# A change to a kernel

A Trainium2 kernel in raw Bass. Each change is traced through the code before it is run; then its result is given, and at the end why.

## The inputs

From the reference program:

~~~python
kernel_name = 'mk_macaron_d1_jaxref_r8_63a2c7'
_drawn_inputs = setup_inputs
def setup_inputs(seed: int=0):
    np.random.seed(seed)
    _w = jnp.asarray
    def _L0_attn_setup():
        import jax, jax.numpy as jnp
        import numpy as np
        HEADS = 16
        DIM_HEAD = 64
        key = jax.random.key(seed)
        ks = jax.random.split(key, 5)
        b, n, dim = (4, 256, 128)
        return {'x': jax.random.normal(ks[0], (b, n, dim), dtype=jnp.float32), 'Wq': jax.random.normal(ks[1], (dim, HEADS * DIM_HEAD), dtype=jnp.float32) * dim ** (-0.5), 'Wkv': jax.random.normal(ks[2], (dim, DIM_HEAD), dtype=jnp.float32) * dim ** (-0.5), 'null_kv': jax.random.normal(ks[3], (DIM_HEAD,), dtype=jnp.float32), 'Wout': jax.random.normal(ks[4], (HEADS * DIM_HEAD, dim), dtype=jnp.float32) * (HEADS * DIM_HEAD) ** (-0.5)}
    _L0_attn_in = _L0_attn_setup()
    def _L0_ffn_setup():
        import jax, jax.numpy as jnp
        import numpy as np
        N_HEADS = 16
        NUM_EXPERTS = 4
        TOP_K = 2
        D_MODEL = 128
        GATE_HID = 128
        key = jax.random.key(seed)
        ks = jax.random.split(key, 12)
        B, T, C, E = (2, 128, D_MODEL, NUM_EXPERTS)
        s = 1.0 / np.sqrt(C)
        return {'hidden_states': jax.random.normal(ks[0], (B, T, C), jnp.float32), 'Wq': jax.random.normal(ks[1], (E, C, C), jnp.float32) * s, 'bq': jnp.zeros((E, C), jnp.float32), 'Wk': jax.random.normal(ks[2], (E, C, C), jnp.float32) * s, 'bk': jnp.zeros((E, C), jnp.float32), 'Wv': jax.random.normal(ks[3], (E, C, C), jnp.float32) * s, 'bv': jnp.zeros((E, C), jnp.float32), 'Wg1': jax.random.normal(ks[4], (C, GATE_HID), jnp.float32) * s, 'bg1': jnp.zeros((GATE_HID,), jnp.float32), 'Wg2': jax.random.normal(ks[5], (GATE_HID, E), jnp.float32) / np.sqrt(GATE_HID), 'bg2': jnp.zeros((E,), jnp.float32), 'Wo': jax.random.normal(ks[6], (C, C), jnp.float32) * s, 'bo': jnp.zeros((C,), jnp.float32)}
    _L0_ffn_in = _L0_ffn_setup()
    _d = {'L0_attn_x': _L0_attn_in['x'], 'L0_attn_Wq': _L0_attn_in['Wq'], 'L0_attn_Wkv': _L0_attn_in['Wkv'], 'L0_attn_null_kv': _L0_attn_in['null_kv'], 'L0_attn_Wout': _L0_attn_in['Wout'], 'L0_ffn_Wq': _L0_ffn_in['Wq'], 'L0_ffn_bq': _L0_ffn_in['bq'], 'L0_ffn_Wk': _L0_ffn_in['Wk'], 'L0_ffn_bk': _L0_ffn_in['bk'], 'L0_ffn_Wv': _L0_ffn_in['Wv'], 'L0_ffn_bv': _L0_ffn_in['bv'], 'L0_ffn_Wg1': _L0_ffn_in['Wg1'], 'L0_ffn_bg1': _L0_ffn_in['bg1'], 'L0_ffn_Wg2': _L0_ffn_in['Wg2'], 'L0_ffn_bg2': _L0_ffn_in['bg2'], 'L0_ffn_Wo': _L0_ffn_in['Wo'], 'L0_ffn_bo': _L0_ffn_in['bo']}
    _x0 = _d['L0_attn_x']
    _d['L0_attn_x'] = jax.random.normal(jax.random.fold_in(jax.random.key(seed), 1), (2, 1024, 128), dtype=_x0.dtype)
    del _x0
    return _d
def setup_inputs(seed=0):
    import zlib
    import numpy as np
    out = dict(_drawn_inputs(seed))
    spreads = {'L0_ffn_bq': (0.0, 0.8),
     'L0_ffn_bk': (0.0, 2.0),
     'L0_ffn_bv': (0.0, 0.1),
     'L0_ffn_bg1': (0.0, 2.0),
     'L0_ffn_bg2': (0.0, 0.8),
     'L0_ffn_bo': (0.0, 0.1)}
    factors = {'L0_ffn_Wg1': 8.0}
    for name, (base, spread) in spreads.items():
        noise = np.random.default_rng([zlib.crc32(name.encode()), seed]).standard_normal(out[name].shape)
        drawn = base * np.exp(spread * noise) if base else spread * noise
        out[name] = jnp.asarray(drawn.astype(out[name].dtype))
    for name, factor in factors.items():
        out[name] = (out[name] * factor).astype(out[name].dtype)
    return out
~~~

## The kernel

This version passes the check below. Parts that the changes do not touch are left out, as marked.

~~~python
from contextlib import ExitStack
import concourse.bass as bass
from concourse import mybir
F32 = mybir.dt.float32
BF16 = mybir.dt.bfloat16
ALU = mybir.AluOpType
ACT = mybir.ActivationFunctionType
AX = mybir.AxisListType.X
P = 128
C = 128
EPS = 1e-5
def build(nc, x_in, a_wq, a_wkv, a_null, a_wout, f_wq, f_bq, f_wk, f_bk, f_wv, f_bv,
          f_wg1, f_bg1, f_wg2, f_bg2, f_wo, f_bo, out):
    B, T, _ = x_in.shape
    NT = T // P
    HALF = 512
    E = f_wq.shape[0]
    FH = 16
    FD = C // FH
    F_SCALE = float(FD) ** -0.5
    UNITS = B * FH
    NB = 4
    SHIFT = 7
    AH, AD = 16, a_wkv.shape[1]
    PAIRS = AH // 2
    A_SCALE = float(AD) ** -0.5
    KEYS = T + 1
    RING = 8
    A_LAG = 4
    MASKED = -1e30
    with ExitStack() as ctx:
        def sb(name, shape, dt=F32):
            return ctx.enter_context(nc.sbuf_tensor(name, shape, dt))
        def sem(name):
            return ctx.enter_context(nc.semaphore(name))
        q_parts_dram = nc.dram_tensor("q_parts_dram", [UNITS, 3, FD, T], BF16)
        k_parts_dram = nc.dram_tensor("k_parts_dram", [UNITS, 3, FD, T], BF16)
        o_dram = nc.dram_tensor("o_dram", [UNITS, FD, 2, 4, HALF], F32)
# ... lines 39 to 80 left out
        ARENA = 159 * 256 + 128
# ... lines 82 to 102 left out
        Q_S_AT = at[0]
        q_s = carve([2, 2, 3, T], BF16)
        a_probs = carve([RING, KEYS + 3])
        PROBS_T_AT = at[0]
# ... lines 107 to 128 left out
        ps = ctx.enter_context(nc.psum_tensor("ps", [P, 8, HALF], F32))
        EXP_BANK = [0, 1, 2] * 5 + [1]
        MAX_BANK = [3, 5]
        PV_BANK = 7
        S_BANK = [3, 0]
        GATE_BANK = [6, 1]
        T_BANK = [5, 6]
# ... lines 136 to 151 left out
        pv_bank_free = sem("pv_bank_free")
# ... lines 153 to 207 left out
        o_loaded = [sem(f"o_loaded_{b}") for b in range(B)]
        den_ready = sem("den_ready")
        den_rec = sem("den_rec")
        on_ready = [sem(f"on_ready_{b}") for b in range(B)]
        y_done = sem("y_done")
        x_ready = sem("x_ready")
        out_stored = sem("out_stored")
        N_W = 14
        STEPS = [(qh, hh, 4 * qh + k) for qh in range(2) for hh in range(2) for k in range(4)]
        NS = len(STEPS)
        USES = [[(k, min(4, qt + 1 - k)) for k in range(0, qt + 1, 4)] for _, _, qt in STEPS]
        FIRST_USE = [sum(len(USES[s]) for s in range(t)) for t in range(NS)]
        Q_STEPS = (0, 3)
        V1_STEPS = range(A_LAG + 1, A_LAG + 5)
        P0_STEPS = (9, 10)
        Y_STEPS = (11, 12)
        V0_STEPS = range(9 + A_LAG, 11 + A_LAG)
        def q_turn(pg, first, h):
            return (2 if first else 4 * pg + 1) + h
        N_USES = sum(len(v) for v in USES)
        HB = FH // NB + 1
        TB = 2 * NT
        block = ctx.enter_context(nc.Block())
        @block.sync
        def _(sp):
            for b in range(B):
                sp.dma_start(x[:, b * NT:(b + 1) * NT, :], x_in[b].rearrange("(t p) c -> p t c", p=P)).then_inc(x_loaded[b], 16)
            for k, w in enumerate((f_wq, f_wk, f_wv)):
                sp.dma_start(w_experts[:, :, k, :], w.rearrange("e c d -> c e d")).then_inc(w_loaded, 16)
            sp.dma_start(w_experts[:, :, 3, :], f_bv.unsqueeze(0).broadcast_to([P, E, C])).then_inc(w_loaded, 16)
            with nc.allow_non_contiguous_dma(reason="biases onto partitions"):
# ... lines 239 to 251 left out
            def store_parts(f, b):
                for i, part_ready in enumerate((part1_ready, part2_ready, part3_ready)):
                    sp.wait_ge(part_ready, 4 * f + 4)
                    for k, dram in enumerate((q_parts_dram, k_parts_dram)):
                        sp.dma_start(dram.ap()[b * FH:(b + 1) * FH, i],
                                     parts[:, k, i, :]).then_inc(parts_stored, 16)
            def load_stacks(g, u, ul, first):
                if not first:
                    sp.wait_ge(scores_done, TB * u - TB * (NB - 1))
# ... lines 261 to 267 left out
            def store_o(g, u, ul):
                sp.wait_ge(o_ready, u + 1)
                for q in range(4):
                    sp.dma_start(o_dram.ap()[bass.ds(ul, 1), :, :, q, :].rearrange("u d k c -> (u d k) c"),
                                 o_unit[32 * q:32 * q + 2 * FD, g % 2, :]).then_inc(o_stored[g % 2], 16)
            def max_rows_in(g, u):
                sp.wait_ge(max_T_ready, u + 1)
                for part in range(2):
                    for blk in range(4):
                        sp.dma_start(
                            q_stack[96 + part:97 + part, g, :].rearrange("p (t b c) -> p t b c", t=NT, b=4)[:, :, blk, :],
                            max_T[32 * blk + NT * part:32 * blk + NT * part + NT, :]).then_inc(max_rows, 16)
            def ffn(ph):
                for b in range(B):
                    store_parts(ph * B + b, b)
                    sp.wait_ge(parts_stored, 96 * (B * ph + b + 1))
                    if b == 0:
                        sp.wait_ge(stacks_clear, 5 * ph + 4)
                        for g in range(NB):
                            load_stacks(g, ph * UNITS + g, g, ph == 0)
                max_rows_in(0, ph * UNITS)
                def load_o(b, u0, u1, stored):
                    for par in range(2):
                        sp.wait_ge(o_stored[par], 32 * UNITS * ph + 64 * ((stored + 1 - par) // 2))
                    sp.dma_start(o_all[(u0 - b * FH) * FD:(u1 - b * FH) * FD, b].rearrange("p k a t -> p (k a t)"),
                                 o_dram.ap()[u0:u1].rearrange("u d k q c -> (u d) (k q c)")).then_inc(o_loaded[b], 16)
                def body(ul, first, last):
                    for g in range(NB):
                        u = ph * UNITS + ul + g
                        if not (last and g == NB - 1):
                            max_rows_in((g + 1) % NB, u + 1)
                        if isinstance(ul, int) and ul == HB * NB and g == 0:
                            load_o(0, 0, FH, ul - 1)
                        if last and g == 1:
                            load_o(1, FH, UNITS - NB, ul)
                        if not (first and g == 0):
                            store_o((g - 1) % NB, u - 1, ul + g - 1)
                        if not last:
                            load_stacks(g, u + NB, ul + g + NB, False)
                body(0, True, False)
                with sp.Fori(1, HB) as i:
                    body(i * NB, False, False)
                for i in range(HB, UNITS // NB):
                    body(i * NB, False, i == UNITS // NB - 1)
                store_o(NB - 1, (ph + 1) * UNITS - 1, UNITS - 1)
                load_o(1, UNITS - NB, UNITS, UNITS)
            def load_wq(par, pg, pl):
                if not isinstance(pg, int) or pg >= 2:
                    sp.wait_ge(proj_done, 2 * pg - 2)
                sp.dma_start(wq_pair[:, par, :], a_wq[:, bass.ds(pl * 2 * AD, 2 * AD)]).then_inc(wq_loaded[par], 16)
# ... lines 318 to 326 left out
            def attention():
                for k in range(2):
                    load_wq(k, k, k)
                build_q_s(0, 0)
                def body(b, pl, last):
                    for k in range(2):
                        pg = b * PAIRS + pl + k
                        if not (last and k == 1):
                            build_q_s((k + 1) % 2, pg + 1)
                        if not last:
                            nxt = pl + k + 2
                            load_wq(k, pg + 2, nxt % PAIRS if isinstance(nxt, int) else nxt)
                for b in range(B):
                    body(b, 0, False)
                    with sp.Fori(1, PAIRS // 2 - 1) as i:
                        body(b, i * 2, False)
                    body(b, PAIRS - 2, b == B - 1)
# ... lines 344 to 351 left out
        def _(pool):
# ... lines 353 to 361 left out
            def wait(semaphore, value):
                pool.wait_ge(semaphore, value)
                pool.sem_inc(pool_waited, 1)
# ... lines 365 to 389 left out
            def clear_stacks(ph):
                if ph:
                    pool.wait_ge(a_scores, NS * PAIRS * B)
                nc.gpsimd.memset(q_stack[:, :, :], 0.0).then_inc(stacks_clear, 1)
                nc.gpsimd.memset(k_stack[:, :, :], 0.0).then_inc(stacks_clear, 1)
                nc.gpsimd.memset(v_unit[:, :, :, :], 0.0).then_inc(stacks_clear, 1)
                pool.wait_ge(stacks_clear, 5 * ph + 3)
                nc.gpsimd.memset(k_stack[96:98, :, :], 1.0).then_inc(stacks_clear, 1)
                pool.wait_ge(stacks_clear, 5 * ph + 4)
                nc.gpsimd.memset(v_unit[:, :, :, 1:2 * FD:2], 1.0).then_inc(stacks_clear, 1)
                pool.wait_ge(stacks_clear, 5 * ph + 5)
            def ffn(ph):
                clear_stacks(ph)
                if ph == 0:
                    pool.wait_ge(aw_loaded, 16 * 5)
                    for h in range(2):
                        nc.gpsimd.tensor_copy(null_sel[h * AD:(h + 1) * AD, h:h + (PAIRS - 1) * (AH + 2) + 1:AH + 2],
                                              null_col[h * AD:(h + 1) * AD, :].broadcast_to([AD, PAIRS])).then_inc(const_ready, 1)
                        pool.wait_ge(const_ready, 10 + h)
                for b in range(B):
                    split(ph * B + b)
                    if b == 0:
                        pool.wait_ge(part3_ready, 4 * (ph * B + 1))
                        pool.wait_ge(v_ready, 2 * (ph * B + 1))
                        for g in range(NB - 1):
                            prepare(g, ph * UNITS + g, g, ph == 0)
                pool.wait_ge(part3_ready, 4 * B * (ph + 1))
                pool.wait_ge(v_ready, 2 * B * (ph + 1))
                def sums():
                    pool.wait_ge(o_loaded[0], 16 * (ph + 1))
                    for g in range(2):
                        s = slice(g * HALF, (g + 1) * HALF)
                        for kind, total in ((1, den), (0, num)):
                            nc.gpsimd.tensor_tensor(total[:, 0, s], o_all[:, 0, kind, 0, s], o_all[:, 0, kind, 1, s],
                                                    ALU.add).then_inc(den_ready, 1)
                    pool.wait_ge(den_ready, 4 * (ph + 1))
                def body(ul, last):
                    for g in range(NB):
                        if not last or g == 0:
                            prepare((g - 1) % NB, ph * UNITS + ul + g - 1 + NB, ul + g - 1 + NB, False)
                        if isinstance(ul, int) and ul == HB * NB and g == 1:
                            sums()
                body(0, False)
                with pool.Fori(1, HB) as i:
                    body(i * NB, False)
                for i in range(HB, UNITS // NB):
                    body(i * NB, i == UNITS // NB - 1)
                for g in range(2):
                    s = slice(g * HALF, (g + 1) * HALF)
                    pool.wait_ge(den_rec, 2 * ph + g + 1)
                    nc.gpsimd.tensor_tensor(num[:, 0, s], num[:, 0, s], den[:, 0, s], ALU.mult).then_inc(on_ready[0], 1)
            def q_third(pg, h):
                s = slice(h * HALF, (h + 1) * HALF)
                wait(q2_ready, 2 * pg + h + 1)
                nc.gpsimd.tensor_tensor(q_part[:, 2, s], q_rest[:, s], q_part[:, 1, s], ALU.subtract).then_inc(q3_ready, 1)
                wait(q3_ready, 2 * pg + h + 1)
            def normalize(pg, t):
                n = 1 + (STEPS[t][2] + 1) * P
                wait(a_rsum_ready, NS * pg + t + 1)
                nc.gpsimd.tensor_scalar(a_probs[:, t % RING, 1:n], a_probs[:, t % RING, 1:n], a_rsum[:, t:t + 1], 1.0,
                                        ALU.mult, ALU.mult).then_inc(a_normed, 1)
                wait(a_normed, NS * pg + t + 1)
            def attention():
                for h in range(2):
                    q_third(0, h)
                def body(pg, last):
                    for k in range(2):
                        for t in range(NS):
                            normalize(pg + k, t)
                            if t - 1 in Q_STEPS and not (last and k == 1):
                                q_third(pg + k + 1, Q_STEPS.index(t - 1))
                with pool.Fori(0, B * PAIRS // 2 - 1) as i:
                    body(i * 2, False)
                body(B * PAIRS - 2, True)
            ffn(0)
            attention()
            ffn(1)
        @block.scalar
        def _(act):
            act.wait_ge(eps_ready, 1)
            act.sem_inc(probs_ready, TB)
            def norm_std(n, b):
                act.wait_ge(mv_ready, n + 1)
                nc.scalar.activation(rstd[:, b * NT:(b + 1) * NT], mean_var[:, b * NT:(b + 1) * NT, 1], ACT.Sqrt,
                                     bias=eps_col[:, 0:1]).then_inc(std_ready, 1)
            def norm_T(n, b, bank=0):
                for h in range(2):
                    act.wait_ge(xT_done, 2 * n + h + 1)
                    nc.scalar.activation(xnT[:, b, h * HALF:(h + 1) * HALF], ps[:, bank + h, :], ACT.Copy,
                                         accum_out=tok_sum[:, b, h:h + 1]).then_inc(xnT_ready, 1)
            def hidden(f):
                act.wait_ge(hid_done, f + 1)
                nc.scalar.activation(hid[:, :], ps[:, GATE_BANK[f % 2], 0:1].to_broadcast([P, P]), ACT.Relu, bias=bg1[:, 0:1],
                                     scale=1.0 / T).then_inc(hid_ready, 1)
            def gate_exp(f):
                act.wait_ge(gexp_in, f + 1)
                nc.scalar.activation(g_s[:, 1, :], g_s[:, 0, :], ACT.Exp).then_inc(gexp_out, 1)
# ... lines 487 to 497 left out
            def wait(semaphore, value):
                act.wait_ge(semaphore, value)
                act.sem_inc(act_waited, 1)
            def values_out(b):
                act.wait_ge(av_done, b + 1)
                nc.scalar.activation(av[:, b, :, :].rearrange("p t d -> p (t d)"), ps[:, 4, :], ACT.Copy).then_inc(av_ready, 1)
            def key_part(b, k):
# ... lines 505 to 510 left out
                else:
                    act.wait_ge(k3_ready, b + 1)
                    nc.scalar.activation(k_a[0:AD, b, 0:KEYS], kvf[0:AD, 0:KEYS], ACT.Copy).then_inc(keys_ready, 1)
            def q_first(pg, par, h):
                if h == 0 and (not isinstance(pg, int) or pg >= 1):
                    act.wait_ge(q_s_loaded[1 - par], 48 * (pg - 1 - (1 - par)) + 96)
                act.wait_ge(proj_done, 2 * pg + h + 1)
                nc.scalar.activation(q_part[:, 0, h * HALF:(h + 1) * HALF], ps[:, PV_BANK, :], ACT.Copy,
                                     scale=A_SCALE).then_inc(q1_ready, 1)
            def q_second(pg, h, k):
                act.wait_ge(pv_bank_free, k + 1)
                nc.scalar.activation(q_part[:, 1, h * HALF:(h + 1) * HALF], q_rest[:, h * HALF:(h + 1) * HALF],
                                     ACT.Copy).then_inc(q2_ready, 1)
            def a_exps(pg, t):
                qh, hh, qt = STEPS[t]
                n = 1 + (qt + 1) * P
                act.wait_ge(a_max, NS * pg + t + 1)
                if t >= RING or not isinstance(pg, int) or pg >= 1:
                    before, pair = (t - RING, pg) if t >= RING else (NS + t - RING, pg - 1)
                    use = FIRST_USE[before] + len(USES[before]) - 1
                    act.wait_ge(tr_done[use % 2], N_USES // 2 * pair + use // 2 + 1)
                nc.scalar.activation(a_probs[:, t % RING, 0:n],
                                     ps[:, S_BANK[t % 2]:S_BANK[t % 2] + (n + HALF - 1) // HALF, :].rearrange("p a b -> p (a b)")[:, 0:n],
                                     ACT.Exp, bias=a_neg_max[:, t:t + 1], accum_out=a_sum[:, t:t + 1]).then_inc(a_exp, 1)
            def a_evac(pg, t):
                qh, hh, qt = STEPS[t]
                for k, (kt, m) in enumerate(USES[t]):
                    use = FIRST_USE[t] + k
                    if use % 2 == 1:
                        act.wait_ge(tr_done[1], N_USES // 2 * pg + use // 2 + 1)
                        nc.scalar.activation(probs_T[qh][:, hh, kt:kt + m, (qt % 4) * P:(qt % 4 + 1) * P],
                                             ps[:, T_BANK[1], 0:m * P].rearrange("p (k q) -> p k q", q=P), ACT.Copy).then_inc(evac_act, 1)
            def p0_evac(b, h, bank):
                act.wait_ge(p0T_done, 2 * b + h + 1)
                if b and h == 0:
                    act.wait_ge(ay_done, 2 * b)
                nc.scalar.activation(p0_T[:, h * HALF:(h + 1) * HALF], ps[0:AH, bank, :], ACT.Copy).then_inc(p0T_ready, 1)
            def attention():
                norm_std(B, 0)
                norm_T(B, 0, 5)
                q_first(0, 0, 0)
                values_out(0)
                key_part(0, 0)
                q_second(0, 0, 0)
                q_first(0, 0, 1)
                key_part(0, 1)
                q_second(0, 1, 1)
                key_part(0, 2)
                for b in range(1, B):
                    norm_std(B + b, b)
                    norm_T(B + b, b, 5)
                    values_out(b)
                    for k in range(3):
                        key_part(b, k)
                act.wait_ge(null_done, 1)
                nc.scalar.activation(null_out[:, :], ps[0:AH, 5, 0:C], ACT.Copy).then_inc(null_ready, 1)
                def body(b, pl, switch, first, last):
                    for k in range(2):
                        pg = b * PAIRS + pl + k
                        turn = switch and k == 0
                        for t in range(NS):
                            if t >= A_LAG:
                                a_evac(pg, t - A_LAG)
                            elif not (first and k == 0):
                                a_evac(pg - 1, NS + t - A_LAG)
                            if turn and t - 1 in P0_STEPS:
                                p0_evac(b - 1, P0_STEPS.index(t - 1), PV_BANK)
                            if t - 1 in Q_STEPS and not (last and k == 1):
                                q_first(pg + 1, (k + 1) % 2, Q_STEPS.index(t - 1))
                            a_exps(pg, t)
                            if t - 1 in Q_STEPS and not (last and k == 1):
                                h = Q_STEPS.index(t - 1)
                                q_second(pg + 1, h, q_turn(pg, first and k == 0, h))
                for b in range(B):
                    body(b, 0, b > 0, b == 0, False)
                    with act.Fori(1, PAIRS // 2 - 1) as i:
                        body(b, i * 2, False, False, False)
                    body(b, PAIRS - 2, False, False, b == B - 1)
                for t in range(NS - A_LAG, NS):
                    a_evac(B * PAIRS - 1, t)
                norm_std(2 * B, 0)
                norm_T(2 * B, 0, 5)
                for h in range(2):
                    p0_evac(B - 1, h, 2 + h)
                hidden(B)
                gate_exp(B)
                split(B)
            def evacuate(g, u):
                act.wait_ge(pv_done, NT // 2 * u + NT // 2)
                act.wait_ge(o_stored[g % 2], 32 * (u - g % 2))
                nc.scalar.activation(o_unit[:, g % 2, :], ps[:, PV_BANK, :], ACT.Copy).then_inc(o_ready, 1)
            def exps(g, u, first):
                for t in range(TB):
                    act.wait_ge(scores_done, TB * u + t + 1)
# ... lines 605 to 609 left out
            def ffn(ph):
                if ph == 0:
                    norm_std(0, 0)
                    norm_std(1, 1)
                    norm_T(0, 0)
                    hidden(0)
                    gate_exp(0)
                else:
                    norm_std(2 * B + 1, 1)
                norm_T(2 * ph * B + 1, 1)
                hidden(ph * B + 1)
                if ph == 0:
                    split(0)
                gate_exp(ph * B + 1)
                split(ph * B + 1)
                def body(ul, first):
                    for g in range(NB):
                        exps(g, ph * UNITS + ul + g, first and g == 0)
                body(0, True)
                with act.Fori(1, UNITS // NB) as i:
                    body(i * NB, False)
                evacuate(NB - 1, ph * UNITS + UNITS - 1)
# ... lines 632 to 635 left out
        def _(dve):
            made = [0]
            def link(ins):
                made[0] += 1
                ins.then_inc(dve_link, 1)
                dve.wait_ge(dve_link, made[0])
            nc.vector.memset(eps_col[:, :], EPS).then_inc(eps_ready, 1)
            dve.sem_inc(max_read, 2)
            def norm(n, b):
                if n < B:
                    dve.wait_ge(x_loaded[b], 16)
                else:
                    dve.wait_ge(x_ready, 2 * (n - B) + 2)
                for t in range(b * NT, (b + 1) * NT):
                    ins = nc.vector.bn_stats(stats[:, t, :], x[:, t, :])
                link(ins)
                for t in range(b * NT, (b + 1) * NT):
                    ins = nc.vector.bn_aggr(mean_var[:, t, :], stats[:, t, :])
                ins.then_inc(mv_ready, 1)
                dve.wait_ge(std_ready, n + 1)
                if n:
                    dve.wait_ge(xT_done, 2 * n)
                link(nc.vector.reciprocal(rstd[:, b * NT:(b + 1) * NT], rstd[:, b * NT:(b + 1) * NT]))
                for t in range(b * NT, (b + 1) * NT):
                    ins = nc.vector.tensor_scalar(xn[:, t % NT, :], x[:, t, :], mean_var[:, t, 0:1], rstd[:, t:t + 1],
                                                  ALU.subtract, ALU.mult)
                    if t % 4 == 3:
                        ins.then_inc(xn_ready, 1)
# ... lines 664 to 730 left out
            def recip_0(ph, g):
                dve.wait_ge(den_ready, 4 * (ph + 1))
                s = slice(g * HALF, (g + 1) * HALF)
                nc.vector.reciprocal(den[:, 0, s], den[:, 0, s]).then_inc(den_rec, 1)
            def normalize_1(ph, g):
                dve.wait_ge(o_loaded[1], 32 * (ph + 1))
                s = slice(g * HALF, (g + 1) * HALF)
                link(nc.vector.tensor_tensor(den[:, 1, s], o_all[:, 1, 1, 0, s], o_all[:, 1, 1, 1, s], ALU.add))
                nc.vector.tensor_tensor(num[:, 1, s], o_all[:, 1, 0, 0, s], o_all[:, 1, 0, 1, s], ALU.add)
                link(nc.vector.reciprocal(den[:, 1, s], den[:, 1, s]))
                nc.vector.tensor_tensor(num[:, 1, s], num[:, 1, s], den[:, 1, s], ALU.mult).then_inc(on_ready[1], 1)
            def finish(f, b):
                for g in range(2):
# ... lines 744 to 746 left out
                    if 2 * n + g:
                        dve.wait_ge(x_ready, 2 * n + g)
                    nc.vector.tensor_tensor(ytmp[:, :, :], ps[:, g, :].rearrange("p (t c) -> p t c", c=C),
                                            bo[:, :].unsqueeze(1).broadcast_to([P, 4, C]), ALU.add).then_inc(dve_link, 1)
                    made[0] += 1
                    dve.wait_ge(dve_link, made[0])
                    nc.vector.scalar_tensor_tensor(xs, ytmp[:, :, :], 0.5, xs, ALU.mult, ALU.add).then_inc(x_ready, 1)
            def keys_in(b):
                if b:
                    dve.wait_ge(keys_ready, b)
                for h in range(2):
                    dve.wait_ge(kv_done, 2 * b + h + 1)
                    ins = nc.vector.tensor_copy(kvf[:, 1 + h * HALF:1 + (h + 1) * HALF], ps[:, 2 + h, :])
                nc.vector.tensor_copy(kvf[:, 0:1], null_col[:, :]).then_inc(kvf_ready, 1)
            def keys_rest(b):
                dve.wait_ge(k_split, 2 * b + 1)
                nc.vector.tensor_tensor(kvr[:, 0:KEYS], kvf[:, 0:KEYS], k_b[:, b, 0:KEYS], ALU.subtract).then_inc(kvr_ready, 1)
                dve.wait_ge(k_split, 2 * b + 2)
                nc.vector.tensor_tensor(k_b[0:AD, b, 0:KEYS], kvr[0:AD, 0:KEYS], k_a[0:AD, b, 0:KEYS], ALU.subtract).then_inc(k3_ready, 1)
            def q_rests(pg, h):
                if h == 0 and (not isinstance(pg, int) or pg >= 1):
                    dve.wait_ge(q3_ready, 2 * pg)
                dve.wait_ge(q1_ready, 2 * pg + h + 1)
                s = slice(h * HALF, (h + 1) * HALF)
                nc.vector.scalar_tensor_tensor(q_rest[:, s], ps[:, PV_BANK, :], A_SCALE, q_part[:, 0, s], ALU.mult,
                                               ALU.subtract).then_inc(pv_bank_free, 1)
            def a_maximum(pg, t):
                n = 1 + (STEPS[t][2] + 1) * P
                dve.wait_ge(a_scores, NS * pg + t + 1)
                nc.vector.tensor_reduce(a_neg_max[:, t:t + 1],
                                        ps[:, S_BANK[t % 2]:S_BANK[t % 2] + (n + HALF - 1) // HALF, :].rearrange("p a b -> p (a b)")[:, 0:n],
                                        AX, ALU.max, negate=True).then_inc(a_max, 1)
            def a_recip(pg, b, pl, t):
                qh, hh, qt = STEPS[t]
                dve.wait_ge(a_exp, NS * pg + t + 1)
                nc.vector.reciprocal(a_rsum[:, t:t + 1], a_sum[:, t:t + 1]).then_inc(a_rsum_ready, 1)
                dve.wait_ge(a_rsum_ready, NS * pg + t + 1)
                nc.vector.tensor_tensor(p0[:, b, qt, bass.ds(2 * pl + hh, 1)], a_probs[:, t % RING, 0:1], a_rsum[:, t:t + 1],
                                        ALU.mult).then_inc(p0_ready, 1)
            def a_evac(pg, t):
                qh, hh, qt = STEPS[t]
                for k, (kt, m) in enumerate(USES[t]):
                    use = FIRST_USE[t] + k
                    if use % 2 == 0:
                        dve.wait_ge(tr_done[0], N_USES // 2 * pg + use // 2 + 1)
                        nc.vector.tensor_copy(probs_T[qh][:, hh, kt:kt + m, (qt % 4) * P:(qt % 4 + 1) * P],
                                              ps[:, T_BANK[0], 0:m * P].rearrange("p (k q) -> p k q", q=P)).then_inc(evac_dve, 1)
            def o_evac(pg, pl, qh):
                dve.wait_ge(apv_done, 2 * pg + qh + 1)
                nc.vector.tensor_scalar(o_T[:, bass.ds(pl, 1), qh * HALF:(qh + 1) * HALF].rearrange("p a b -> p (a b)"),
                                        ps[:, PV_BANK, :], 1.0, None, ALU.mult).then_inc(pv_bank_free, 1)
            def add_out(b, g, bank):
                dve.wait_ge(ay_done, 2 * b + g + 1)
                xs = x[:, b * NT + 4 * g:b * NT + 4 * g + 4, :].rearrange("p t c -> p (t c)")
                nc.vector.tensor_tensor(xs, ps[:, bank, :], xs, ALU.add).then_inc(x_ready, 1)
            def attention():
                keys_rest(0)
                for b in range(1, B):
                    norm(B + b, b)
                    keys_in(b)
                    keys_rest(b)
                def body(b, pl, switch, first, last):
                    for k in range(2):
                        pg = b * PAIRS + pl + k
                        turn = switch and k == 0
                        before = (b - 1, PAIRS - 1) if turn else (b, pl + k - 1)
                        for t in range(NS):
                            a_maximum(pg, t)
                            if t >= A_LAG:
                                a_evac(pg, t - A_LAG)
                            elif not (first and k == 0):
                                a_evac(pg - 1, NS + t - A_LAG)
                            if t >= 2:
                                a_recip(pg, b, pl + k, t - 2)
                            elif not (first and k == 0):
                                a_recip(pg - 1, *before, NS + t - 2)
                            if t - 1 in Q_STEPS and not (last and k == 1):
                                q_rests(pg + 1, Q_STEPS.index(t - 1))
                            if t - 1 == V1_STEPS[-1] and not (first and k == 0):
                                o_evac(pg - 1, before[1], 1)
                            if turn and t - 1 in Y_STEPS:
                                add_out(b - 1, Y_STEPS.index(t - 1), PV_BANK)
                            if t - 1 == V0_STEPS[-1]:
                                o_evac(pg, pl + k, 0)
                for b in range(B):
                    body(b, 0, b > 0, b == 0, False)
                    with dve.Fori(1, PAIRS // 2 - 1) as i:
                        body(b, i * 2, False, False, False)
                    body(b, PAIRS - 2, False, False, b == B - 1)
                pg = B * PAIRS - 1
                for t in range(NS - 2, NS):
                    a_recip(pg, B - 1, PAIRS - 1, t)
                for t in range(NS - A_LAG, NS):
                    a_evac(pg, t)
                norm(2 * B, 0)
                o_evac(pg, PAIRS - 1, 1)
                gating(B, 0)
                add_out(B - 1, 0, 0)
                project(B, 0)
                add_out(B - 1, 1, 1)
            def ffn(ph):
                if ph == 0:
                    norm(0, 0)
                norm(2 * ph * B + 1, 1)
                if ph == 0:
                    gating(0, 0)
                    project(0, 0)
                gating(ph * B + 1, 1)
                project(ph * B + 1, 1)
                with dve.Fori(0, HB) as i:
                    for g in range(NB):
                        maxima(g, ph * UNITS + i * NB + g)
                for i in range(HB, UNITS // NB):
                    for g in range(NB):
                        maxima(g, ph * UNITS + i * NB + g)
                    if i < HB + 2:
                        recip_0(ph, i - HB)
                finish(ph * B, 0)
                if ph == 0:
                    norm(B, 0)
                normalize_1(ph, 0)
                if ph == 0:
                    q_rests(0, 0)
                    keys_in(0)
                normalize_1(ph, 1)
                if ph == 0:
                    q_rests(0, 1)
                finish(ph * B + 1, 1)
# ... lines 875 to 878 left out
        def _(pe):
            pe.wait_ge(const_ready, 5)
            pe.wait_ge(w_loaded, 16 * 12)
            def norm_T(n, b, bank=0):
                for h in range(2):
                    pe.wait_ge(xn_ready, 2 * n + h + 1)
                    for t in range(4):
                        ins = nc.tensor.transpose(ps[:, bank + h, t * P:(t + 1) * P], xn[:, 4 * h + t, :], ident[:, :])
                    ins.then_inc(xT_done, 1)
            def gates(n, f, b):
                pe.wait_ge(xnT_ready, 2 * n + 2)
                for h in range(2):
                    ins = nc.tensor.matmul(ps[:, GATE_BANK[b], 0:1], wg1[:, :], tok_sum[:, b, h:h + 1], start=h == 0, stop=h == 1)
                ins.then_inc(hid_done, 1)
                pe.wait_ge(hid_ready, f + 1)
                nc.tensor.matmul(ps[:, GATE_BANK[b], 8:8 + E], hid[:, :], wg2[:, :], start=True, stop=True).then_inc(logits_done, 1)
            def project(f, b):
                pe.wait_ge(mix_ready, f + 1)
# ... lines 897 to 899 left out
                for c in range(4):
                    nc.tensor.matmul(ps[:, 2 + c, :], w_mix[:, b, c // 2, :], xnT[:, b, (c % 2) * HALF:(c % 2 + 1) * HALF],
                                     start=True, stop=True).then_inc(qk_done, 1)
                for g in range(2):
                    for t in range(4):
# ... lines 905 to 938 left out
            LAG = 2
# ... lines 940 to 953 left out
            def finish(ph, b):
                for g in range(2):
                    pe.wait_ge(on_ready[b], 2 * ph + g + 1)
                    for t in range(4):
                        ins = nc.tensor.matmul(ps[:, g, t * C:(t + 1) * C], num[:, b, (4 * g + t) * P:(4 * g + t + 1) * P],
                                               wo[:, :], start=True, stop=True)
                    ins.then_inc(y_done, 1)
# ... lines 961 to 972 left out
            def queries(pg, k, b, par, h):
                if h == 0:
                    pe.wait_ge(wq_loaded[par], 8 * (pg - par) + 16)
                if not isinstance(pg, int) or k > 0:
                    pe.wait_ge(pv_bank_free, k)
                nc.tensor.matmul(ps[:, PV_BANK, :], wq_pair[:, par, :], xnT[:, b, h * HALF:(h + 1) * HALF],
                                 start=True, stop=True).then_inc(proj_done, 1)
# ... lines 980 to 997 left out
            def a_transposes(pg, t):
                qh, hh, qt = STEPS[t]
                pe.wait_ge(a_normed, NS * pg + t + 1)
                for k, (kt, m) in enumerate(USES[t]):
                    use = FIRST_USE[t] + k
                    if use >= 2 or not isinstance(pg, int) or pg >= 1:
                        pe.wait_ge(evac_act if use % 2 else evac_dve, N_USES // 2 * pg + use // 2)
                    for j in range(m):
                        ins = nc.tensor.transpose(ps[:, T_BANK[use % 2], j * P:(j + 1) * P],
                                                  a_probs[:, t % RING, 1 + (kt + j) * P:1 + (kt + j + 1) * P], ident[:, :])
                    ins.then_inc(tr_done[use % 2], 1)
            def a_values(pg, b, qh, k0, part):
                nk = 4 * (qh + 1)
                if part == 0:
                    last = [s for s in range(NS) if STEPS[s][0] == qh][-1]
                    done = (FIRST_USE[last] + len(USES[last])) // 2
                    pe.wait_ge(evac_dve, N_USES // 2 * pg + done)
                    pe.wait_ge(evac_act, N_USES // 2 * pg + done)
                    pe.wait_ge(pv_bank_free, k0)
                for kt in (2 * part, 2 * part + 1):
                    q0 = max(0, kt - 4 * qh) * P
                    for hh in range(2):
                        ins = nc.tensor.matmul(ps[hh * AD:(hh + 1) * AD, PV_BANK, q0:HALF], av[:, b, kt, :],
                                               probs_T[qh][:, hh, kt, q0:HALF], start=kt == 0, stop=kt == nk - 1)
                if kt == nk - 1:
                    ins.then_inc(apv_done, 1)
            def p0_transposes(b, h, bank):
                if h == 0:
                    pe.wait_ge(p0_ready, NS * PAIRS * (b + 1))
                for t in range(4):
                    ins = nc.tensor.transpose(ps[0:AH, bank, t * P:(t + 1) * P], p0[:, b, 4 * h + t, :], ident[:, :])
                ins.then_inc(p0T_done, 1)
            def outputs(b, g, bank):
                for t in range(4):
                    tok = slice((4 * g + t) * P, (4 * g + t + 1) * P)
                    for p in range(PAIRS):
                        nc.tensor.matmul(ps[:, bank, t * C:(t + 1) * C], o_T[:, p, tok], wout[:, p, :], start=p == 0, stop=False)
                    ins = nc.tensor.matmul(ps[:, bank, t * C:(t + 1) * C], p0_T[:, tok], null_out[:, :], start=False, stop=True)
                ins.then_inc(ay_done, 1)
            def attention():
# ... lines 1038 to 1041 left out
                pe.wait_ge(xnT_ready, 2 * 2 * B)
                for p in range(PAIRS):
                    ins = nc.tensor.matmul(ps[0:AH, 5, 0:C], null_sel[:, p * AH:(p + 1) * AH], wout[:, p, :],
                                           start=p == 0, stop=p == PAIRS - 1)
                ins.then_inc(null_done, 1)
                pe.wait_ge(keys_ready, B)
                pe.wait_ge(av_ready, B)
                pe.wait_ge(null_ready, 1)
                def body(b, pl, switch, first, last):
                    for k in range(2):
                        pg = b * PAIRS + pl + k
                        turn = switch and k == 0
                        bb = b - 1 if turn else b
                        bn = b + 1 if isinstance(pl, int) and pl + k == PAIRS - 1 else b
                        no_q = last and k == 1
                        for t in range(NS):
                            a_score_tile(pg, b, k, t)
                            if t >= A_LAG:
                                a_transposes(pg, t - A_LAG)
                            elif not (first and k == 0):
                                a_transposes(pg - 1, NS + t - A_LAG)
                            if t in Q_STEPS and not no_q:
                                h = Q_STEPS.index(t)
                                queries(pg + 1, q_turn(pg, first and k == 0, h), bn, (k + 1) % 2, h)
                            if t in V1_STEPS and not (first and k == 0):
                                a_values(pg - 1, bb, 1, 4 * pg + (1 if no_q else 3), V1_STEPS.index(t))
                            if turn and t in P0_STEPS:
                                h = P0_STEPS.index(t)
                                if h == 0:
                                    pe.wait_ge(pv_bank_free, 4 * pg + 4)
                                else:
                                    pe.wait_ge(p0T_ready, 2 * (b - 1) + 1)
                                p0_transposes(b - 1, h, PV_BANK)
                            if turn and t in Y_STEPS:
                                g = Y_STEPS.index(t)
                                if g == 0:
                                    pe.wait_ge(p0T_ready, 2 * b)
                                else:
                                    pe.wait_ge(x_ready, 2 * B + 2 * b - 1)
                                outputs(b - 1, g, PV_BANK)
                            if t in V0_STEPS:
                                if turn and t == V0_STEPS[0]:
                                    pe.wait_ge(x_ready, 2 * B + 2 * b)
                                a_values(pg, b, 0, 4 * pg + (2 if no_q else 4), V0_STEPS.index(t))
                for b in range(B):
                    body(b, 0, b > 0, b == 0, False)
                    with pe.Fori(1, PAIRS // 2 - 1) as i:
                        body(b, i * 2, False, False, False)
                    body(b, PAIRS - 2, False, False, b == B - 1)
                pg = B * PAIRS - 1
                for t in range(NS - A_LAG, NS):
                    a_transposes(pg, t)
                for part in range(4):
                    a_values(pg, B - 1, 1, 4 * pg + 3, part)
                norm_T(2 * B, 0, 5)
                pe.wait_ge(a_exp, NS * (pg + 1))
                for h in range(2):
                    p0_transposes(B - 1, h, 2 + h)
                gates(2 * B, B, 0)
                pe.wait_ge(p0T_ready, 2 * B)
                pe.wait_ge(pv_bank_free, 4 * (pg + 1))
                outputs(B - 1, 0, 0)
                project(B, 0)
                outputs(B - 1, 1, 1)
            def ffn(ph):
                if ph == 0:
                    norm_T(0, 0)
                    gates(0, 0, 0)
                norm_T(2 * ph * B + 1, 1)
                gates(2 * ph * B + 1, ph * B + 1, 1)
                if ph == 0:
                    project(0, 0)
                project(ph * B + 1, 1)
                pe.wait_ge(qkf_ready, 4 * B * (ph + 1))
                pe.wait_ge(v_ready, 2 * B * (ph + 1))
                u0 = ph * UNITS
                for t in range(NT):
                    max_tile(0, u0, t)
                for t in range(SHIFT):
                    max_tile(1, u0 + 1, t)
                for g in range(NB):
                    unit(g, u0 + g, g == 0, NB)
                with pe.Fori(1, UNITS // NB - 1) as i:
                    for g in range(NB):
                        unit(g, i * NB + (u0 + g), False, NB)
                for g in range(NB):
                    unit(g, u0 + UNITS - NB + g, False, NB - 1 - g)
                values(NB - 1, u0 + UNITS - 1, NT // 2 - 1)
                finish(ph, 0)
                if ph == 0:
                    norm_T(B, 0, 5)
                    pe.wait_ge(xnT_ready, 2 * B + 2)
                    queries(0, 0, 0, 0, 0)
                    keys(0)
                    queries(0, 1, 0, 0, 1)
                finish(ph, 1)
# ... lines 1138 to 1140 left out
_INS = ["L0_attn_x", "L0_attn_Wq", "L0_attn_Wkv", "L0_attn_null_kv", "L0_attn_Wout", "L0_ffn_Wq", "L0_ffn_bq", "L0_ffn_Wk",
        "L0_ffn_bk", "L0_ffn_Wv", "L0_ffn_bv", "L0_ffn_Wg1", "L0_ffn_bg1", "L0_ffn_Wg2", "L0_ffn_bg2", "L0_ffn_Wo", "L0_ffn_bo"]
def kernel(**inputs):
# ... lines 1144 to 1149 left out
    for name in _INS:
        a = _np.ascontiguousarray(inputs[name])
        arrays[f"in_{name}"] = a
        args.append(nc.dram_tensor(f"in_{name}", a.shape, _mybir.dt.from_np(a.dtype), kind="ExternalInput").ap())
    x_shape = inputs["L0_attn_x"].shape
    args.append(nc.dram_tensor("out_0", x_shape, _mybir.dt.float32, kind="ExternalOutput").ap())
# ... lines 1156 to 1159 left out
~~~

## The check

Each version is built for the chip and then run in the instruction-level simulator with its race detector on. The run must end, and the outputs must be finite and agree with the reference within bounds. A version can fail by a data race, a semaphore race, a deadlock, NaN or inf, wrong values, a read of memory that it has not written, or a refusal by the build. The simulator fills memory that was never written with NaN and refuses most reads of bytes that still belong to an earlier tile.

## Change 1, to the kernel above

~~~diff
--- before.py
+++ after.py
@@ -217,13 +217,14 @@
         NS = len(STEPS)
         USES = [[(k, min(4, qt + 1 - k)) for k in range(0, qt + 1, 4)] for _, _, qt in STEPS]
         FIRST_USE = [sum(len(USES[s]) for s in range(t)) for t in range(NS)]
-        Q_STEPS = (0, 3)
+        V0_STEPS = (0, 1)
         V1_STEPS = range(A_LAG + 1, A_LAG + 5)
         P0_STEPS = (9, 10)
         Y_STEPS = (11, 12)
-        V0_STEPS = range(9 + A_LAG, 11 + A_LAG)
-        def q_turn(pg, first, h):
-            return (2 if first else 4 * pg + 1) + h
+        def q_steps(turn):
+            return (3, 13 if turn else 10)
+        def q_uses(pg, first, h):
+            return 2 + h if first else 4 * pg + 1 + 2 * h
         N_USES = sum(len(v) for v in USES)
         HB = FH // NB + 1
         TB = 2 * NT
@@ -452,15 +453,18 @@
             def attention():
                 for h in range(2):
                     q_third(0, h)
-                def body(pg, last):
+                def body(pg, switch, last):
                     for k in range(2):
+                        q = q_steps(switch and k == 0)
                         for t in range(NS):
                             normalize(pg + k, t)
-                            if t - 1 in Q_STEPS and not (last and k == 1):
-                                q_third(pg + k + 1, Q_STEPS.index(t - 1))
-                with pool.Fori(0, B * PAIRS // 2 - 1) as i:
-                    body(i * 2, False)
-                body(B * PAIRS - 2, True)
+                            if t - 1 in q and not (last and k == 1):
+                                q_third(pg + k + 1, q.index(t - 1))
+                for b in range(B):
+                    body(b * PAIRS, b > 0, False)
+                    with pool.Fori(1, PAIRS // 2 - 1) as i:
+                        body(i * 2 + b * PAIRS, False, False)
+                    body(b * PAIRS + PAIRS - 2, False, b == B - 1)
             ffn(0)
             attention()
             ffn(1)
@@ -568,6 +572,7 @@
                     for k in range(2):
                         pg = b * PAIRS + pl + k
                         turn = switch and k == 0
+                        q = q_steps(turn)
                         for t in range(NS):
                             if t >= A_LAG:
                                 a_evac(pg, t - A_LAG)
@@ -575,12 +580,12 @@
                                 a_evac(pg - 1, NS + t - A_LAG)
                             if turn and t - 1 in P0_STEPS:
                                 p0_evac(b - 1, P0_STEPS.index(t - 1), PV_BANK)
-                            if t - 1 in Q_STEPS and not (last and k == 1):
-                                q_first(pg + 1, (k + 1) % 2, Q_STEPS.index(t - 1))
+                            if t - 1 in q and not (last and k == 1):
+                                q_first(pg + 1, (k + 1) % 2, q.index(t - 1))
                             a_exps(pg, t)
-                            if t - 1 in Q_STEPS and not (last and k == 1):
-                                h = Q_STEPS.index(t - 1)
-                                q_second(pg + 1, h, q_turn(pg, first and k == 0, h))
+                            if t - 1 in q and not (last and k == 1):
+                                h = q.index(t - 1)
+                                q_second(pg + 1, h, q_uses(pg, first and k == 0, h))
                 for b in range(B):
                     body(b, 0, b > 0, b == 0, False)
                     with act.Fori(1, PAIRS // 2 - 1) as i:
@@ -809,6 +814,7 @@
                     for k in range(2):
                         pg = b * PAIRS + pl + k
                         turn = switch and k == 0
+                        q = q_steps(turn)
                         before = (b - 1, PAIRS - 1) if turn else (b, pl + k - 1)
                         for t in range(NS):
                             a_maximum(pg, t)
@@ -820,14 +826,14 @@
                                 a_recip(pg, b, pl + k, t - 2)
                             elif not (first and k == 0):
                                 a_recip(pg - 1, *before, NS + t - 2)
-                            if t - 1 in Q_STEPS and not (last and k == 1):
-                                q_rests(pg + 1, Q_STEPS.index(t - 1))
+                            if t - 1 == V0_STEPS[-1] and not (first and k == 0):
+                                o_evac(pg - 1, before[1], 0)
+                            if t - 1 in q and not (last and k == 1):
+                                q_rests(pg + 1, q.index(t - 1))
                             if t - 1 == V1_STEPS[-1] and not (first and k == 0):
                                 o_evac(pg - 1, before[1], 1)
                             if turn and t - 1 in Y_STEPS:
                                 add_out(b - 1, Y_STEPS.index(t - 1), PV_BANK)
-                            if t - 1 == V0_STEPS[-1]:
-                                o_evac(pg, pl + k, 0)
                 for b in range(B):
                     body(b, 0, b > 0, b == 0, False)
                     with dve.Fori(1, PAIRS // 2 - 1) as i:
@@ -836,6 +842,7 @@
                 pg = B * PAIRS - 1
                 for t in range(NS - 2, NS):
                     a_recip(pg, B - 1, PAIRS - 1, t)
+                o_evac(pg, PAIRS - 1, 0)
                 for t in range(NS - A_LAG, NS):
                     a_evac(pg, t)
                 norm(2 * B, 0)
@@ -1051,6 +1058,7 @@
                     for k in range(2):
                         pg = b * PAIRS + pl + k
                         turn = switch and k == 0
+                        q = q_steps(turn)
                         bb = b - 1 if turn else b
                         bn = b + 1 if isinstance(pl, int) and pl + k == PAIRS - 1 else b
                         no_q = last and k == 1
@@ -1060,15 +1068,19 @@
                                 a_transposes(pg, t - A_LAG)
                             elif not (first and k == 0):
                                 a_transposes(pg - 1, NS + t - A_LAG)
-                            if t in Q_STEPS and not no_q:
-                                h = Q_STEPS.index(t)
-                                queries(pg + 1, q_turn(pg, first and k == 0, h), bn, (k + 1) % 2, h)
+                            if t in V0_STEPS and not (first and k == 0):
+                                a_values(pg - 1, bb, 0, 4 * pg, V0_STEPS.index(t))
+                            if t in q and not no_q:
+                                h = q.index(t)
+                                if turn and h == 1:
+                                    pe.wait_ge(x_ready, 2 * B + 2 * b)
+                                queries(pg + 1, q_uses(pg, first and k == 0, h), bn, (k + 1) % 2, h)
                             if t in V1_STEPS and not (first and k == 0):
-                                a_values(pg - 1, bb, 1, 4 * pg + (1 if no_q else 3), V1_STEPS.index(t))
+                                a_values(pg - 1, bb, 1, 4 * pg + (1 if no_q else 2), V1_STEPS.index(t))
                             if turn and t in P0_STEPS:
                                 h = P0_STEPS.index(t)
                                 if h == 0:
-                                    pe.wait_ge(pv_bank_free, 4 * pg + 4)
+                                    pe.wait_ge(pv_bank_free, 4 * pg + 3)
                                 else:
                                     pe.wait_ge(p0T_ready, 2 * (b - 1) + 1)
                                 p0_transposes(b - 1, h, PV_BANK)
@@ -1079,16 +1091,14 @@
                                 else:
                                     pe.wait_ge(x_ready, 2 * B + 2 * b - 1)
                                 outputs(b - 1, g, PV_BANK)
-                            if t in V0_STEPS:
-                                if turn and t == V0_STEPS[0]:
-                                    pe.wait_ge(x_ready, 2 * B + 2 * b)
-                                a_values(pg, b, 0, 4 * pg + (2 if no_q else 4), V0_STEPS.index(t))
                 for b in range(B):
                     body(b, 0, b > 0, b == 0, False)
                     with pe.Fori(1, PAIRS // 2 - 1) as i:
                         body(b, i * 2, False, False, False)
                     body(b, PAIRS - 2, False, False, b == B - 1)
                 pg = B * PAIRS - 1
+                for part in range(2):
+                    a_values(pg, B - 1, 0, 4 * pg + 2, part)
                 for t in range(NS - A_LAG, NS):
                     a_transposes(pg, t)
                 for part in range(4):
~~~

### Trace

1. Hunks in order.
   - Constants: `V0_STEPS` becomes (0, 1). `q_steps(turn)` gives (3, 10) or (3, 13). `q_uses` replaces `q_turn` as the `pv_bank_free` count.
   - Pool: `body(pg, switch, last)`, run once per batch, with `q_third` at the new steps.
   - ACT: `q_first` and `q_second` at the new steps (q_part, PV_BANK 7).
   - DVE: `o_evac(pg - 1, before[1], 0)` at t=2, `q_rests` at the new steps, and the last `o_evac(pg, PAIRS - 1, 0)` after the loop.
   - PE: `a_values(pg - 1, bb, 0, ...)` at t=0,1, queries at the new steps, an `x_ready` wait before the turn's second query, V1 count `4 * pg + 2`, P0 count `4 * pg + 3`, and a trailing V0.

2. Do the `pv_bank_free` counts match the order of bank 7 uses?
   - ffn(0) leaves 2 (`q_rests(0, 0)` and `q_rests(0, 1)`).
   - pg=0: queries wait for 2 and 3, leaving 4.
   - pg=1: V0(0) waits `4 * pg` = 4, query h0 waits 5, V1 waits 6, query h1 waits 7, leaving 8.
   - pg=7: 28, 29, 30, 31, leaving 32.
   - pg=8 (turn): V0 32, h0 33, V1 34, P0 waits `4 * pg + 3` = 35, h1 35 after the outputs, leaving 36.
   - pg=15, no queries: V0 60, V1 61. The tail waits 62 for V0 and 63 for V1, and `outputs` waits 64.
   - DVE increments in the same order: t=2, t=4, t=9, t=11 (or 14). Every count matches.

3. Can a bank 7 read be overtaken? ACT reads it in `q_first`. DVE's `q_rests` waits `q1_ready` before reading and then increments `pv_bank_free`, so the next PE write follows both reads. On the turn, P0 is read by ACT at t=10 and 11, and Y0 waits `p0T_ready, 2 * b`. Y1 waits `x_ready` 2B+2b-1 = 5. The moved query h1 waits `x_ready, 2 * B + 2 * b` = 6, which is the second `add_out`. That line keeps the query off the output sums.

4. Does delayed V0 still find its probabilities? `a_values(pg - 1, bb, 0, ...)` reads `probs_T[0]` at PE t=0,1. The next write there is the evacuation of step 0 of pg, which waits `tr_done` from transposes issued at PE t=4. TensorE matmuls start and complete in program order (the Trainium skill's TensorE page), so that `tr_done` covers the V0 reads. Part 0 waits both evacuation counts, with done = (7+1)//2 = 4 for qh=0. `bb` is b-1 on the turn, so `av` is the right batch.

5. Is `o_T` complete for `outputs(b - 1)`? At pg=8, DVE writes pair `before[1]` = 7, half 0 at t=2 and half 1 at t=9. PE waits for 35 before P0, and outputs follow. Pair 0 of batch 1 is overwritten only at pg=9, t=2, after `apv_done` of matmuls queued behind the outputs. In the loops `before[1]` is `pl + k - 1`, a form already used for half 1. The new operands are existing buffers with existing shapes.

6. Tail: after its loop DVE runs `a_recip` 14 and 15, then `o_evac(15, 7, 0)`, which waits `apv_done` 31. PE issues V0 directly after its loop, needing evacuations of steps 0 to 7 only, all made inside the loop. DVE then evacuates steps 12 to 15, which PE transposes next. No cycle there.

7. Query splits, ordinary pair. PE h1 at t=10, ACT and DVE at t=11, and Pool calls `q_third` after `normalize(pg, 11)`. That waits for `a_recip(pg, 11)`, which DVE issues at its t=13 of the same pair. DVE's `a_maximum(pg, 13)` needs only the current pair's scores. So `q3_ready` of the next pair arrives before the pair ends. At h0, Pool's `normalize(pg, 4)` needs DVE t=6, and neither PE t=5 nor t=6 needs `q_third`. Both close.

8. Query splits, turn pair pg=8 with k=0. `q_steps(True)` is (3, 13), so Pool reaches `q_third(9, 1)` at t=14, but the code puts `normalize(pg + k, t)` first. `normalize(8, 14)` does `wait(a_rsum_ready, NS * pg + t + 1)` = 143. Who makes the 143rd increment? DVE `a_recip(8, 14)`. In the loop `a_recip` runs on t-2, so t=14 of pair 8 comes at t=0 of pg=9, by `a_recip(pg - 1, *before, NS + t - 2)`. Ahead of it in the same DVE iteration stands `a_maximum(9, 0)`, with `a_scores, NS * pg + t + 1` = 145. The first score tile of pair 9 must therefore be finished before Pool may make the third part of pair 9's second half.

9. Does that score tile need the second half? `a_score_tile` and `build_q_s` are partly left out, so their waits cannot be quoted. Tile 0 is qt=0, whose columns lie in half 0, so a load by halves would avoid the cycle.
   - The printed `q_s_loaded[1 - par]` wait of `48 * (pg - 1 - (1 - par)) + 96` shows six DMAs per pair on one semaphore per parity.
   - If half of them were awaited separately, 48 could be reached by a mix of increments from both halves. The DMA page says an intermediate value does not tell which bytes have landed, unless sync separates the halves.
   - `q_s` is [2, 2, 3, T] and the parts were previously finished at steps 0 and 3, long before the pair ended, which suits whole-T loads: two heads by three slots.
   A wait for all 96 is the likely reading, though not a printed one.

10. With whole loads the ring at the first turn is: Pool `normalize(8, 14)` waits for DVE `a_recip(8, 14)`; DVE stands in `a_maximum(9, 0)`; PE's tile (9, 0) waits for `q_s` of pair 9; sync's `build_q_s(1, 9)` waits for `q3_ready` = 20; and that increment is behind `normalize(8, 14)` in Pool's queue. No engine leaves it. In the earlier version `q_third(9, 1)` followed `normalize(8, 4)`, whose reciprocal comes at DVE t=6, so no ring existed.

11. Remaining places. `q_first` at h==0 waits for pair pg's whole `q_s` load before q_part is rewritten; h1 is later still. `q_rests` h==0 waits `q3_ready, 2 * pg`, protecting `q_rest`. `load_wq` for pair pg+2 waits `proj_done` 2pg+2, and both projections of pair pg precede pair pg's work.

12. Weighing: bank 7 counts, `probs_T`, `o_T` and the tail all agree. One fault remains, the step 13 query of the turn pair, whose Pool part sits behind a reciprocal that DVE makes only after the next pair's first maximum. It does not depend on timing if the q_s load is whole. The forecast is a hang at pair 8 to 9, with the doubt resting on the unprinted load granularity.

Verdict before the run: it deadlocks (chance of passing: 27 in 100).

### Result

The version deadlocked.

~~~text
DeadlockException: Deadlock detected!
simulate(): machine quiescent with 18 timeline(s) still parked — deadlock:
  core 0 I-13197: parked on SemWait { wait: SyncWait { sync_type: semaphore, id: 119, ant_name: Some("q_s_loaded_1"), wait_mode: sem_ge_imm, wait_value: Some(480), wait_reg: None }, receive_overhead_ns: 12 }
  core 0 I-2493: parked on SemWait { wait: SyncWait { sync_type: semaphore, id: 123, ant_name: Some("a_rsum_ready"), wait_mode: sem_ge_imm, wait_value: Some(143), wait_reg: None }, receive_overhead_ns: 8 }
  core 0 I-4726: parked on SemWait { wait: SyncWait { sync_type: semaphore, id: 127, ant_name: Some("tr_done_1"), wait_mode: sem_ge_imm, wait_value: Some(105), wait_reg: None }, receive_overhead_ns: 8 }
  core 0 I-745: parked on SemWait { wait: SyncWait { sync_type: semaphore, id: 116, ant_name: Some("q3_ready"), wait_mode: sem_ge_imm, wait_value: Some(20), wait_reg: None }, receive_overhead_ns: 0 }
  core 0 I-7955: parked on SemWait { wait: SyncWait { sync_type: semaphore, id: 120, ant_name: Some("a_scores"), wait_mode: sem_ge_imm, wait_value: Some(145), wait_reg: None }, receive_overhead_ns: 7 }
[cut]
~~~

## Trying a fix

Steps 8 and 10 found this fault. Pool is parked on `a_rsum_ready` 143 and sync on `q3_ready` 20, with `q_s_loaded_1` 480 and `a_scores` 145 behind them; the message is cut. The repair must place `q_third(9, 1)` ahead of `normalize(8, 14)` in Pool's queue.

~~~diff
--- before.py
+++ after.py
@@ -458,7 +458,7 @@
                         q = q_steps(switch and k == 0)
                         for t in range(NS):
-                            normalize(pg + k, t)
                             if t - 1 in q and not (last and k == 1):
                                 q_third(pg + k + 1, q.index(t - 1))
+                            normalize(pg + k, t)
                 for b in range(B):
                     body(b * PAIRS, b > 0, False)
~~~

Before `q_third(9, 1)` Pool now needs only `normalize(8, 13)`, whose reciprocal DVE makes at t=15 of pair 8. The projection, `q_first`, `q_rests` and `q_second` need no later Pool work, so the ring opens. Risks are unprinted uses of `pool_waited`, whose increments change order, and the last V0, which now follows the final scores that `clear_stacks` awaits; a stack overlapping `probs_T[0]` would race. Both seem less likely than a pass. Chance of passing: 77 in 100.

The patched version passed the check.

The pass confirms that the swap opens the ring; no chip ran it. It cures the fault and swaps Pool's order at every query step, though only the turn pair needed it, so `normalize` there waits behind `q_third`. The try's "must place" is too strong: DVE could instead issue `a_recip(8, 14)` before `a_maximum(9, 0)`, which no run tested. Giving `q3_ready` to sync, and the worries over `pool_waited` and over a stack that overlaps `probs_T[0]`, were guesses at left-out lines.

## Why change 1 failed

The deciding rule comes from the code: each queue holds its later instructions behind a wait, and these waits form a ring. Before the change `Q_STEPS = (0, 3)` made Pool issue the third parts after `normalize` at t=1 and t=4, whose reciprocals DVE makes within the same pair. A chip would hang too, since no timing opens the ring.

The trace in hindsight. The verdict was right. Steps 8 and 10 decided it.

Step 1 says that Pool's `body` is run once per batch. It covers two pairs and runs four times per batch: once before `pool.Fori(1, PAIRS // 2 - 1)`, twice in it and once after it.

Step 9 says "the parts were previously finished at steps 0 and 3". Those are PE's query steps; Pool's `if t - 1 in Q_STEPS` made the third parts at t=1 and t=4, as step 10 itself uses for the second half.

Step 9 also rested on left-out lines of `a_score_tile` and `build_q_s`, and took the whole-load wait as a likely reading. The 480 in the message, 48·8+96, is the count of the whole load of pair 9 and bears that reading out. The patched version keeps the bank 7 counts and the tail.

To carry over. When a producer step is moved late in a software-pipelined loop, find where the lagged values that its queue waits for ahead of it are made. If the queue that makes one of them must first pass a wait that depends, directly or through other queues, on the produced data, the queues form a ring.
